# A change to a kernel

A Trainium2 kernel in Tile for eight cores. Each change is traced through the code before it is run; then its result is given, and at the end why.

## The inputs

From the reference program:

~~~python
kernel_name = 'mk_xattn_ffn_d1_seqx_r8_f7040b'
~~~

The reference program's inputs, by name, type and shape, before any split over the cores:

~~~text
x: bfloat16 [16, 128, 256]
ctx_2048: bfloat16 [16, 128, 256]
L0_xattn_Wq: bfloat16 [512, 256]
L0_xattn_Wk: bfloat16 [256, 64]
L0_xattn_Wv: bfloat16 [256, 64]
L0_xattn_Wsk: bfloat16 [256, 64]
L0_xattn_Wsv: bfloat16 [256, 64]
L0_xattn_Wo: bfloat16 [256, 256]
L0_ffn_w1: bfloat16 [1024, 256]
L0_ffn_w2: bfloat16 [256, 1024]
~~~

## The kernel

This version passes the check below.

~~~python
import ml_dtypes
import numpy as np
import concourse.bass as bass
import concourse.tile as tile
from concourse import mybir
from concourse.libnrt import CoreAddress, get_dma_mask_from_physical, logical_to_physical_core_id
ACT = mybir.ActivationFunctionType
ALU = mybir.AluOpType
ENG = mybir.EngineType
BF = mybir.dt.bfloat16
F16 = mybir.dt.float16
F32 = mybir.dt.float32
AX = mybir.AxisListType
EPS = 1e-5
MAGIC = 1536.0
NEG = -1.0e30
ALL = [list(range(8))]
def input_shard_spec():
    eight = ("core_a", "core_b", "hbm")
    return {
        "x": (eight, None, None),
        "ctx_2048": (eight, None, None),
        "L0_ffn_w1": (eight, None),
        "L0_ffn_w2": (None, eight),
    }
def _bias_table():
    kk = np.arange(32)[:, None]
    qq = np.arange(32)[None, :]
    def lane(delta, window):
        ok = (delta >= 0) & (delta < window)
        return delta, ok
    main = [lane(32 + qq - kk, 64), lane(32 + qq - kk, 32), lane(qq - kk, 64), lane(qq - kk, 32)]
    extra = [lane(qq - kk, 64), lane(qq - kk, 32), lane(64 + qq - kk, 64), lane(64 + qq - kk, 64)]
    out = np.zeros((128, 8, 3, 4, 32), np.float32)
    for h in range(32):
        slope = 2.0 ** (-8.0 * h / 32)
        for t, lanes in enumerate((main, main, extra)):
            for l, (delta, ok) in enumerate(lanes):
                r = 32 * ((l + (h // 4) % 2) % 4)
                out[r : r + 32, h // 4, t, h % 4] = np.where(ok, -slope * delta, NEG)
    return out.reshape(128, 3072).astype(ml_dtypes.bfloat16)
def kernel(tc, ins, outs):
    nc = tc.nc
    out = outs[0]
    x, ctxt = ins["x"], ins["ctx_2048"]
    bias_d = nc.inline_tensor(_bias_table(), name="bias_tab")
    ident_d = nc.inline_tensor(np.eye(128, dtype=np.float32).astype(ml_dtypes.bfloat16), name="ident_tab")
    gm = np.zeros((128, 4), np.float32)
    for p in range(128):
        gm[p, (p % 32) // 8] = 1.0 / np.sqrt(8.0)
    gmask_d = nc.inline_tensor(gm, name="gmask_tab")
    with (
        tc.sbuf_pool(name="const", bufs=1) as cp,
        tc.sbuf_pool(name="work", bufs=2) as wp,
        tc.sbuf_pool(name="pexp", bufs=8) as pp,
        tc.psum_pool(name="psum", bufs=1) as ps_pool,
    ):
        def bank(shape, dtype, name, b):
            return ps_pool.tile(shape, dtype, name=name, offset=2048 * b)
        xs = cp.tile([128, 2, 256], BF, name="xs")
        cs = cp.tile([128, 2, 256], BF, name="cs")
        wq = cp.tile([128, 4, 256], BF, name="wq")
        wk = cp.tile([128, 2, 2, 64], BF, name="wk")
        wv = cp.tile([128, 2, 2, 64], BF, name="wv")
        wo = cp.tile([128, 2, 256], BF, name="wo")
        woc = cp.tile([128, 2, 257], BF, name="woc")
        ws = cp.tile([128, 2, 256], BF, name="ws")
        bt = cp.tile([128, 8, 3, 128], BF, name="bt")
        idb = cp.tile([128, 128], BF, name="idb")
        idh = cp.tile([128, 128], F16, name="idh")
        gmask = cp.tile([128, 4], F32, name="gmask")
        mhalf = cp.tile([128, 4], F32, name="mhalf")
        ones = cp.tile([128, 128], F32, name="ones")
        warm = cp.tile([128, 512], BF, name="warm")
        dummy = cp.tile([128, 1], F32, name="dummy")
        wkx = cp.tile([128, 2, 2, 8, 4, 8], BF, name="wkx")
        vt = [cp.tile([128, 6, 8, 32], BF, name=f"vt{b}") for b in range(2)]
        atc = cp.tile([128, 2, 2, 128], BF, name="atc")
        atx = [cp.tile([128, 2, 128], BF, name=f"atx{b}") for b in range(2)]
        kt = [cp.tile([128, 2, 4, 2, 32], BF, name=f"kt{b}") for b in range(2)]
        kx = [cp.tile([128, 2, 3, 128], BF, name=f"kx{b}") for b in range(2)]
        qb = [cp.tile([128, 2, 4, 128], BF, name=f"qb{b}") for b in range(2)]
        pv = [bank([128, 2, 4, 32], F32, "pv0", 6), None]
        ss = cp.tile([128, 2], F32, name="ss")
        rs = cp.tile([128, 8, 2], F32, name="rs")
        wt_mine = cp.tile([128, 4, 128], BF, name="wt_mine")
        wt = cp.tile([128, 8, 4, 128], BF, name="wt")
        mine = [cp.tile([128, 256], BF, name=f"mine{b}") for b in range(2)]
        ev = [cp.tile([128, 8, 256], BF, name=f"ev{b}") for b in range(2)]
        irms = cp.tile([128, 2], F32, name="irms")
        rms = cp.tile([128, 2], F32, name="rms")
        V, S, G, T = nc.vector, nc.scalar, nc.gpsimd, nc.tensor
        with (
            tc.manual_schedule(engines={ENG.PE, ENG.Activation, ENG.DVE, ENG.Pool, ENG.SP}),
            tc.collective(
                replica_groups=ALL, shared_outs=[rs[:], wt[:], ev[0][:], ev[1][:]], sems=4
            ) as cc,
        ):
            sem_ss, sem_wt, sem_0, sem_1 = cc.sems
            btv = bias_d[:, :].rearrange("p (h t c) -> p h t c", h=8, t=3)
            nc.sync.dma_start(out=xs[:], in_=x.rearrange("b t d -> t b d"))
            S.dma_start(out=cs[:], in_=ctxt.rearrange("b t d -> t b d"))
            nc.sync.dma_start(out=idb[:], in_=ident_d[:, :])
            S.dma_start(out=wk[:, 0], in_=ins["L0_xattn_Wsk"].rearrange("(k p) c -> p k c", p=128))
            nc.sync.dma_start(out=wk[:, 1], in_=ins["L0_xattn_Wk"].rearrange("(k p) c -> p k c", p=128))
            nc.sync.dma_start(out=wq[:], in_=ins["L0_xattn_Wq"].rearrange("(k p) c -> p k c", p=128))
            nc.sync.dma_start(out=gmask[:], in_=gmask_d[:, :])
            nc.sync.dma_start(out=bt[:, 0:2], in_=btv[:, 0:2])
            nc.sync.dma_start(out=ws[:, 0], in_=ins["L0_ffn_w1"][:, :])
            nc.sync.dma_start(
                out=ws[:, 1].rearrange("p (k f) -> p k f", k=2),
                in_=ins["L0_ffn_w2"].rearrange("(k p) f -> p k f", p=128),
            )
            nc.sync.dma_start(out=wv[:, 0], in_=ins["L0_xattn_Wsv"].rearrange("(k p) c -> p k c", p=128))
            nc.sync.dma_start(out=wv[:, 1], in_=ins["L0_xattn_Wv"].rearrange("(k p) c -> p k c", p=128))
            nc.sync.dma_start(out=bt[:, 2:8], in_=btv[:, 2:8])
            nc.sync.dma_start(out=wo[:], in_=ins["L0_xattn_Wo"].rearrange("(k p) c -> p k c", p=128))
            V.memset(warm[:].bitcast(F32), 0.0)
            V.memset(dummy[:], 0.0)
            for b in range(2):
                V.memset(vt[b][:].rearrange("p t h d -> p (t h d)").bitcast(F32), 0.0)
            S.activation(out=dummy[:], in_=dummy[:], func=ACT.Exp)
            G.memset(mhalf[:, 0:2], -0.5)
            G.memset(mhalf[:, 2:4], 0.5)
            G.memset(ones[:], 1.0)
            blocks = (1, 2, 3, 0, 2, 3)
            cols = [16 * (i % 2) for i in blocks]
            def init_v(b):
                for ty, lo, n in ((0, 0, 4), (1, 0, 4), (2, 0, 4), (3, 0, 2), (4, 3, 1), (5, 2, 1)):
                    for l in range(lo, lo + n) if n < 4 else (None,):
                        r = slice(0, 128) if l is None else slice(32 * l, 32 * l + 32)
                        G.memset(vt[b][r, ty, :, cols[ty] + 8 : cols[ty] + 9], 1.0)
            G.memset(kx[0][:], 0.0)
            init_v(0)
            def expand_k(s, eng):
                eng(
                    out=wkx[:, s].rearrange("p k h g d -> p (k h) g d"),
                    in_=wk[:, s].rearrange("p k (h d) -> p (k h) d", d=8).unsqueeze(2).broadcast_to([128, 16, 4, 8]),
                )
            expand_k(0, S.copy)
            def wake(n, bk):
                t = bank([128, 512], F32, f"wake{wake.n}", bk)
                wake.n += 1
                for _ in range(n):
                    T.matmul(t[:], warm[:, 0:128], warm[:], start=True, stop=True, skip_group_check=True)
            wake.n = 0
            wake(6, 2)
            mvs, ves, rstd, xn, xc = [], [], [], [], []
            for b in range(2):
                st = wp.tile([128, V.BN_STATS_DIM], F32, name=f"st{b}")
                mv = cp.tile([128, 3], F32, name=f"mv{b}")
                V.bn_stats(out=st[:], in_=xs[:, b])
                V.bn_aggr(out=mv[:, 0:2], in_=st[:])
                V.tensor_scalar(out=mv[:, 2:3], in0=mv[:, 1:2], scalar1=EPS, scalar2=None, op0=ALU.add)
                r = cp.tile([128, 1], F32, name=f"rstd{b}")
                G.tensor_tensor(out=r[:], in0=mv[:, 2:3], in1=mhalf[:, 0:1], op=ALU.pow)
                mvs.append(mv)
                rstd.append(r)
                xn.append(cp.tile([128, 256], BF, name=f"xn{b}"))
                xc.append(cp.tile([128, 256], F32, name=f"xc{b}"))
                if b == 0:
                    expand_k(1, G.tensor_copy)
            G.memset(kx[1][:], 0.0)
            init_v(1)
            tpc = bank([128, 4, 128], BF, "tpc", 4)
            for b in range(2):
                for c in range(2):
                    T.transpose(tpc[:, 2 * b + c], cs[:, b, c * 128 : c * 128 + 128], idb[:])
            S.copy(out=atc[:].rearrange("p b k t -> p (b k) t"), in_=tpc[:])
            wake(1, 2)
            def norm(b):
                V.tensor_scalar(
                    out=xn[b][:], in0=xs[:, b], scalar1=mvs[b][:, 0:1], scalar2=rstd[b][:, 0:1], op0=ALU.subtract, op1=ALU.mult
                )
                tp = bank([128, 2, 128], BF, f"tpx{b}", (5, 3)[b])
                for c in range(2):
                    T.transpose(tp[:, c], xn[b][:, c * 128 : c * 128 + 128], idb[:])
                V.tensor_copy(out=atx[b][:], in_=tp[:])
            def act(b, s, kc):
                return atc[:, b, kc] if s == 0 else atx[b][:, kc]
            kps, qps = {}, {}
            def proj_kq(b, ch):
                if b == 0 or ch == 0:
                    nch = 1 if b == 0 else 2
                    kt_ = bank([128, nch, 2, 128], F32, f"kp{b}{ch}", ((0, 4)[ch], 7)[b])
                    qt_ = bank([128, nch, 128], F32, f"qp{b}{ch}", ((1, 5)[ch], 4)[b])
                    for k in range(nch):
                        kps[b, ch + k] = kt_[:, k]
                        qps[b, ch + k] = qt_[:, k : k + 1]
                kp, qp = kps[b, ch], qps[b, ch]
                for s in range(2):
                    for kc in range(2):
                        T.matmul(
                            kp[:, s],
                            wkx[:, s, kc, 4 * ch : 4 * ch + 4].rearrange("p h g d -> p (h g d)"),
                            act(b, s, kc),
                            start=(kc == 0),
                            stop=(kc == 1),
                        )
                for kc in range(4):
                    T.matmul(
                        qp[:, 0], wq[:, kc, ch * 128 : ch * 128 + 128], act(b, kc // 2, kc % 2), start=(kc == 0), stop=(kc == 3)
                    )
            def evac_k(b, ch):
                S.copy(
                    out=kt[b][:, ch].rearrange("p c s k -> p s c k"),
                    in_=kps[b, ch].rearrange("p s (c k) -> p s c k", k=32),
                )
            def extra_k(b, chs):
                G.tensor_copy(out=kx[b][:, chs, 0, 0:64], in_=kt[b][:, chs, 0].rearrange("p h s k -> p h (s k)"))
                G.tensor_copy(out=kx[b][:, chs, 1, 96:128], in_=kt[b][:, chs, 0, 0])
                G.tensor_copy(out=kx[b][:, chs, 2, 64:96], in_=kt[b][:, chs, 1, 0])
            def evac_q(b, ch):
                V.tensor_tensor(
                    out=qb[b][:, ch],
                    in0=qps[b, ch].broadcast_to([128, 4, 128]),
                    in1=gmask[:].unsqueeze(2).broadcast_to([128, 4, 128]),
                    op=ALU.mult,
                )
            vps = {}
            def proj_v(b):
                vps[b] = vp = bank([128, 4, 64], F32, f"vp{b}", 5 - b)
                for i in range(4):
                    lanes = ((0, i), (1, i), (0, i + 1), (1, i + 1)) if i < 3 else ((0, 0), (1, 0), (0, 1), (0, 0))
                    for kc in range(2):
                        for l, (s, c) in enumerate(lanes):
                            T.matmul(
                                vp[32 * l : 32 * l + 32, i],
                                act(b, s, kc)[:, 32 * c : 32 * c + 32],
                                wv[:, s, kc],
                                start=(kc == 0),
                                stop=(kc == 1),
                                tile_position=(0, 32 * l),
                                skip_group_check=True,
                            )
            def evac_v(b):
                vp = vps[b]
                V.tensor_copy(
                    out=vt[b][:, 0:3:2, :, 16:24], in_=vp[:, 0:3:2].rearrange("p i (h d) -> p i h d", d=8)
                )
                V.tensor_copy(out=vt[b][:, 1, :, 0:8], in_=vp[:, 1].rearrange("p (h d) -> p h d", d=8))
                for ty, l, n in ((3, 0, 2), (4, 3, 1), (5, 2, 1)):
                    r = slice(32 * l, 32 * l + 32 * n)
                    V.tensor_copy(
                        out=vt[b][r, ty, :, cols[ty] : cols[ty] + 8], in_=vp[r, 3].rearrange("p (h d) -> p h d", d=8)
                    )
            pes = {}
            def scores(u):
                b, ch, jp = u // 4, (u // 2) % 2, u % 2
                ps = bank([128, 2, 512], F32, f"sc{u}", (2, 0)[u % 2])
                for jj in range(2):
                    hk = ch * 4 + jp * 2 + jj
                    for l in range(4):
                        k = 32 * ((l + jj) % 4)
                        src = bt[k : k + 32, hk]
                        T.matmul(
                            ps[32 * l : 32 * l + 32, jj],
                            idb[k : k + 32, k : k + 32],
                            bass.AP(src.tensor, src.offset, [src.ap[0], [128, 2], [128, 2], [1, 128]]),
                            start=True, stop=False, skip_group_check=True, tile_position=(k, 32 * l),
                        )
                for t in range(3):
                    for jj in range(2):
                        j = jp * 2 + jj
                        r = slice(32 * j, 32 * j + 32)
                        i = t + 1
                        T.matmul(
                            ps[:, jj, 128 * t : 128 * t + 128],
                            kt[b][r, ch, t : t + 2].rearrange("p c s k -> p (c s k)"),
                            qb[b][r, ch, :, 32 * i : 32 * i + 32],
                            start=False, stop=False, skip_group_check=True, tile_position=(32 * j, 0),
                        )
                for t, i in enumerate((0, 2, 3)):
                    for jj in range(2):
                        j = jp * 2 + jj
                        r = slice(32 * j, 32 * j + 32)
                        T.matmul(
                            ps[:, jj, 384:512],
                            kx[b][r, ch, t],
                            qb[b][r, ch, :, 32 * i : 32 * i + 32],
                            start=False, stop=(t == 2), skip_group_check=True, tile_position=(32 * j, 0),
                        )
                scps[u] = ps
                if u < 7:
                    exps(u)
            scps = {}
            def exps(u):
                ps = scps[u]
                pe = pp.tile([128, 2, 4, 128], BF, name="pe")
                S.activation(
                    out=pe[:].rearrange("p a b c -> p (a b c)"), in_=ps[:].rearrange("p a b -> p (a b)"), func=ACT.Exp
                )
                pes[u] = pe
            def values(u0):
                b, ch = u0 // 4, (u0 // 2) % 2
                pvt = pv[ch]
                for t in (0, 3, 1, 2, 4, 5):
                    for j in range(4):
                        T.matmul(
                            pvt[32 * j : 32 * j + 32, blocks[t] // 2].rearrange("p g q -> p (g q)"),
                            vt[b][:, t, ch * 4 + j],
                            pes[u0 + j // 2][:, j % 2, min(t, 3)],
                            start=(t in (0, 1)), stop=(t in (3, 5)), skip_group_check=True, tile_position=(0, 32 * j),
                        )
            ots = {}
            heads = {}
            def heads_a(b, ch):
                tq = wp.tile([128, 2, 4, 2, 16], F32, name="tq")
                V.transpose(
                    out=tq[:].rearrange("p t g s d -> p (t g s d)"), in_=pv[ch][:].rearrange("p t g q -> p (t g q)")
                )
                heads[b, ch] = [tq]
            def heads_b(b, ch):
                rc = wp.tile([128, 2, 2, 4, 1], F32, name="rc")
                V.reciprocal(
                    out=rc[:, :, :, :, 0], in_=heads[b, ch][0][:, :, :, :, 8].rearrange("p t g s -> p t s g")
                )
                heads[b, ch].append(rc)
            def heads_c(b, ch):
                tq, rc = heads[b, ch]
                on = wp.tile([128, 2, 2, 4, 8], BF, name="on")
                for t in range(2):
                    V.tensor_tensor(
                        out=on[:, t], in0=tq[:, t, :, :, 0:8].rearrange("p g s d -> p s g d"),
                        in1=rc[:, t].broadcast_to([128, 2, 4, 8]), op=ALU.mult,
                    )
                heads[b, ch].append(on)
            def heads_d(b, ch):
                ot = wp.tile([128, 128], BF, name=f"ot{ch}")
                V.transpose(out=ot[:], in_=heads[b, ch][2][:].rearrange("p t s g d -> p (t s g d)"))
                ots[b, ch] = ot
            def weights_sumsq():
                sq = wp.tile([128, 256], BF, name="sq")
                for w in range(2):
                    S.activation(out=sq[:], in_=ws[:, w], func=ACT.Square, accum_out=ss[:, w : w + 1])
                inc = cc.remote_dma_broadcast_einops(rs[:], ss[:], remote_sem=sem_ss, repeat="R p f -> S p R f")
                cc.wait_inc(sem_ss, inc, acquire=[rs[:]])
            ms = cp.tile([128, 2], F32, name="ms")
            tot = cp.tile([128, 2], F32, name="tot")
            def weights_sum():
                V.tensor_reduce(out=tot[:], in_=rs[:].rearrange("p r w -> p w r"), axis=AX.X, op=ALU.add)
            def weights_scale():
                tp = bank([128, 2], F32, "wtot", 4)
                T.matmul(tp[:], ones[:], tot[:], start=True, stop=True)
                V.tensor_scalar(out=ms[:], in0=tp[:], scalar1=1.0 / (1024 * 256), scalar2=EPS, op0=ALU.mult, op1=ALU.max)
                G.tensor_tensor(out=rms[:], in0=ms[:], in1=mhalf[:, 0:2], op=ALU.pow)
            wf = cp.tile([128, 4, 128], F16, name="wf")
            def weights_quant():
                for w in range(2):
                    G.tensor_scalar(
                        out=wf[:, 2 * w : 2 * w + 2].rearrange("p a b -> p (a b)"), in0=ws[:, w],
                        scalar1=rms[:, w : w + 1], scalar2=MAGIC, op0=ALU.mult, op1=ALU.add,
                    )
                G.tensor_tensor(out=irms[:], in0=ms[:], in1=mhalf[:, 2:4], op=ALU.pow)
            def weights_turn():
                wtr.append(bank([128, 4, 128], F16, "wtr", 5))
                for c in range(4):
                    T.transpose(wtr[0][:, c], wf[:, c], idh[:])
            wtr = []
            def weights_clip():
                tp = wtr[0]
                wc = wp.tile([128, 4, 128], F16, name="wc")
                V.tensor_scalar(out=wc[:], in0=tp[:], scalar1=MAGIC + 1.0, scalar2=MAGIC - 1.0, op0=ALU.min, op1=ALU.max)
                wtr.append(wc)
            def weights_share():
                wc = wtr[1]
                V.tensor_scalar(out=wt_mine[:], in0=wc[:], scalar1=-MAGIC, scalar2=None, op0=ALU.add)
                inc = cc.remote_dma_broadcast_einops(
                    wt[:].rearrange("p r c f -> p r (c f)"), wt_mine[:].rearrange("p c f -> p (c f)"),
                    remote_sem=sem_wt, repeat="R p f -> S p R f",
                )
                cc.wait_inc(sem_wt, inc, acquire=[wt[:]])
            wsum = cp.tile([128, 2], F32, name="wsum")
            def sum_wo():
                V.tensor_reduce(out=wsum[:], in_=wo[:], axis=AX.X, op=ALU.add)
            def center_wo():
                wneg = wp.tile([128, 2], F32, name="wneg")
                G.tensor_scalar(out=wneg[:], in0=wsum[:], scalar1=-1.0 / 256.0, scalar2=0.0, op0=ALU.mult, op1=ALU.add)
                for c in range(2):
                    G.tensor_scalar(
                        out=woc[:, c, 0:256], in0=wo[:, c], scalar1=wneg[:, c : c + 1], scalar2=1.0, op0=ALU.add, op1=ALU.mult
                    )
                    G.tensor_scalar(
                        out=woc[:, c, 256:257], in0=wneg[:, c : c + 1], scalar1=-1.0, scalar2=0.0, op0=ALU.mult, op1=ALU.add
                    )
            def center_x():
                for b in range(2):
                    nm = wp.tile([128, 1], F32, name="nm")
                    G.tensor_scalar(out=nm[:], in0=mvs[b][:, 0:1], scalar1=-1.0, scalar2=0.0, op0=ALU.mult, op1=ALU.add)
                    G.tensor_scalar(out=xc[b][:], in0=xs[:, b], scalar1=nm[:], scalar2=1.0, op0=ALU.add, op1=ALU.mult)
            st = [dict(), dict()]
            def project(b, bk):
                st[b]["yp"] = yp = bank([128, 257], F32, f"yp{b}", bk)
                for ch in range(2):
                    T.matmul(yp[:], ots[b, ch][:], woc[:, ch], start=(ch == 0), stop=(ch == 1))
            def residual(b):
                c = wp.tile([128, 256], F32, name="cx")
                V.tensor_tensor(out=c[:], in0=st[b]["yp"][:, 0:256], in1=xc[b][:], op=ALU.add)
                st[b]["c"] = c
            def row_max(b):
                sc = wp.tile([128, 4], F32, name="scal")
                V.tensor_reduce(out=sc[:, 0:1], in_=st[b]["c"][:], axis=AX.X, op=ALU.max, apply_absolute_value=True)
                st[b]["sc"] = sc
            def row_square(b):
                st[b]["vs"] = vs = wp.tile([128, 1], F32, name="vs")
                jk = wp.tile([128, 256], BF, name="jkv")
                S.activation(out=jk[:], in_=st[b]["c"][:], func=ACT.Square, accum_out=vs[:])
            def row_scale(b):
                sc = st[b]["sc"]
                V.tensor_scalar(
                    out=sc[:, 1:2], in0=sc[:, 0:1], scalar1=float(EPS * np.sqrt(EPS)), scalar2=1.0 / 127.0, op0=ALU.max, op1=ALU.mult
                )
            def row_quant(b):
                sc, c = st[b]["sc"], st[b]["c"]
                st[b]["uq"] = uq = wp.tile([128, 256], F16, name="uq")
                V.reciprocal(out=sc[:, 2:3], in_=sc[:, 1:2])
                V.tensor_scalar(out=uq[:], in0=c[:], scalar1=sc[:, 2:3], scalar2=MAGIC, op0=ALU.mult, op1=ALU.add)
            def row_rest(b):
                sc, vs = st[b]["sc"], st[b]["vs"]
                m1 = wp.tile([128, 1], F32, name="m1")
                V.tensor_tensor(out=m1[:], in0=st[b]["yp"][:, 256:257], in1=mvs[b][:, 0:1], op=ALU.add)
                hs = wp.tile([128, 4], F32, name="hs")
                G.tensor_scalar(out=hs[:, 1:2], in0=vs[:], scalar1=1.0 / 256.0, scalar2=EPS, op0=ALU.mult, op1=ALU.add)
                G.tensor_tensor(out=hs[:, 2:3], in0=hs[:, 1:2], in1=mhalf[:, 0:1], op=ALU.pow)
                G.tensor_tensor(out=hs[:, 0:1], in0=sc[:, 1:2], in1=irms[:, 0:1], op=ALU.mult)
                G.tensor_tensor(out=hs[:, 3:4], in0=hs[:, 0:1], in1=hs[:, 2:3], op=ALU.mult)
                x1 = wp.tile([128, 256], F32, name="x1")
                G.tensor_scalar(out=x1[:], in0=st[b]["c"][:], scalar1=m1[:], scalar2=1.0, op0=ALU.add, op1=ALU.mult)
                st[b].update(x1=x1, hs=hs)
            def turn(b, bk):
                st[b]["tp"] = tp = bank([128, 2, 128], F16, f"tpu{b}", bk)
                for k in range(2):
                    T.transpose(tp[:, k], st[b]["uq"][:, k * 128 : k * 128 + 128], idh[:])
            def turn_evac(b, eng):
                st[b]["uqt"] = uqt = wp.tile([128, 2, 128], BF, name="uqt")
                if eng is V:
                    V.tensor_scalar(out=uqt[:], in0=st[b]["tp"][:], scalar1=-MAGIC, scalar2=None, op0=ALU.add)
                else:
                    S.activation(out=uqt[:], in_=st[b]["tp"][:], func=ACT.Copy, bias=-MAGIC)
            def ffn_b(b, bk):
                uqt = st[b]["uqt"]
                st[b]["hp"] = []
                for hf in range(2):
                    hp = bank([128, 512], F32, f"hp{b}{hf}", bk[hf])
                    for c in range(2):
                        T.matmul(hp[:], uqt[:, c], wt[:, 4 * hf : 4 * hf + 4, c], start=(c == 0), stop=(c == 1))
                    st[b]["hp"].append(hp)
            def gelu(b):
                hg = wp.tile([128, 1024], F32, name="hg")
                for hf in range(2):
                    S.activation(
                        out=hg[:, 512 * hf : 512 * hf + 512], in_=st[b]["hp"][hf][:], func=ACT.Gelu, scale=st[b]["hs"][:, 3:4]
                    )
                st[b]["hg"] = hg
            def absmax_a(b, hf, eng=V):
                if hf == 0:
                    st[b]["hm"] = wp.tile([128, 3], F32, name="hm")
                eng.tensor_reduce(
                    out=st[b]["hm"][:, hf : hf + 1], in_=st[b]["hg"][:, 512 * hf : 512 * hf + 512], axis=AX.X, op=ALU.max,
                    apply_absolute_value=True,
                )
            def absmax_b(b):
                hm = st[b]["hm"]
                st[b]["s2"] = s2 = wp.tile([128, 3], F32, name="s2")
                V.tensor_scalar(out=hm[:, 2:3], in0=hm[:, 0:1], scalar1=hm[:, 1:2], scalar2=EPS, op0=ALU.max, op1=ALU.max)
                V.tensor_scalar(out=s2[:, 0:1], in0=hm[:, 2:3], scalar1=1.0 / 127.0, scalar2=None, op0=ALU.mult)
                V.reciprocal(out=s2[:, 1:2], in_=s2[:, 0:1])
            def requant(b, parts):
                hg, s2 = st[b]["hg"], st[b]["s2"]
                st[b]["hq"] = hq = wp.tile([128, 1024], F16, name="hq")
                for eng, lo, hi in parts:
                    if eng is S:
                        S.activation(out=hq[:, lo:hi], in_=hg[:, lo:hi], func=ACT.Copy, scale=s2[:, 1:2], bias=MAGIC)
                    else:
                        eng.tensor_scalar(
                            out=hq[:, lo:hi], in0=hg[:, lo:hi], scalar1=s2[:, 1:2], scalar2=MAGIC, op0=ALU.mult, op1=ALU.add
                        )
                G.tensor_tensor(out=s2[:, 2:3], in0=s2[:, 0:1], in1=irms[:, 1:2], op=ALU.mult)
            def turn_h(b, bk):
                tps = []
                for hf in range(2):
                    tp = bank([128, 4, 128], F16, f"tph{b}{hf}", bk[hf])
                    for f in range(4):
                        T.transpose(tp[:, f], st[b]["hq"][:, (4 * hf + f) * 128 : (4 * hf + f) * 128 + 128], idh[:])
                    tps.append(tp)
                st[b]["tps"] = tps
            def hq_evac(b, engs):
                st[b]["hqt"] = hqt = wp.tile([128, 8, 128], BF, name="hqt")
                for hf in range(2):
                    if engs[hf] is V:
                        V.tensor_scalar(
                            out=hqt[:, 4 * hf : 4 * hf + 4], in0=st[b]["tps"][hf][:], scalar1=-MAGIC, scalar2=None, op0=ALU.add
                        )
                    else:
                        S.activation(out=hqt[:, 4 * hf : 4 * hf + 4], in_=st[b]["tps"][hf][:], func=ACT.Copy, bias=-MAGIC)
            def ffn_c(b, bk):
                st[b]["fp"] = fp = bank([128, 256], F32, f"fp{b}", bk)
                for f in range(8):
                    T.matmul(fp[:], st[b]["hqt"][:, f], wt[:, f, 2:4], start=(f == 0), stop=(f == 7))
            def result(b):
                V.scalar_tensor_tensor(
                    out=mine[b][:], in0=st[b]["fp"][:], scalar=st[b]["s2"][:, 2:3], in1=st[b]["x1"][:], op0=ALU.mult, op1=ALU.add
                )
            ov = out.rearrange("(r b) t d -> b t r d", r=8)
            def send(b):
                sem = (sem_0, sem_1)[b]
                for arm in tc.SwitchCoreId([ENG.Pool, ENG.SP], n=256):
                    rank = arm.logical % 8
                    cores = [logical_to_physical_core_id(arm.logical - rank + r, arm.node_id_4) for r in range(8)]
                    masks = [get_dma_mask_from_physical(c, cores[0]) for c in cores]
                    if rank:
                        root = CoreAddress.from_physical(cores[0])
                        cc.remote_dma(
                            ev[b][:, rank], mine[b][:], remote_sem=sem, pid=root.pnc, routing_id=root.rid,
                            dma_engine_mask=masks[rank],
                        )
                    else:
                        nc.sync.dma_start(out=ov[b][:, 0], in_=mine[b][:])
                        cc.wait_inc(sem, sum(bin(m).count("1") for m in masks[1:]), acquire=[ev[b][:]])
                        nc.sync.dma_start(out=ov[b][:, 1:8], in_=ev[b][:, 1:8])
            norm(0)
            proj_kq(0, 0)
            norm(1)
            evac_k(0, 0)
            extra_k(0, slice(0, 1))
            evac_q(0, 0)
            proj_kq(0, 1)
            evac_k(0, 1)
            extra_k(0, slice(1, 2))
            evac_q(0, 1)
            weights_sumsq()
            G.tensor_copy(out=idh[:], in_=idb[:])
            scores(0)
            scores(1)
            weights_sum()
            sum_wo()
            weights_scale()
            proj_v(0)
            evac_v(0)
            weights_quant()
            scores(2)
            proj_kq(1, 0)
            proj_kq(1, 1)
            evac_k(1, 0)
            evac_k(1, 1)
            extra_k(1, slice(0, 2))
            center_wo()
            evac_q(1, 0)
            evac_q(1, 1)
            pv[1] = bank([128, 2, 4, 32], F32, "pv1", 7)
            scores(3)
            values(0)
            weights_turn()
            heads_a(0, 0)
            weights_clip()
            heads_b(0, 0)
            weights_share()
            center_x()
            heads_c(0, 0)
            scores(4)
            values(2)
            heads_d(0, 0)
            scores(5)
            heads_a(0, 1)
            heads_b(0, 1)
            heads_c(0, 1)
            heads_d(0, 1)
            proj_v(1)
            scores(6)
            evac_v(1)
            project(0, 5)
            residual(0)
            scores(7)
            row_square(0)
            exps(7)
            row_max(0)
            S.activation(out=dummy[:], in_=dummy[:], func=ACT.Gelu)
            values(4)
            row_scale(0)
            row_quant(0)
            turn(0, 4)
            heads_a(1, 0)
            turn_evac(0, V)
            heads_b(1, 0)
            values(6)
            heads_c(1, 0)
            row_rest(0)
            ffn_b(0, (4, 5))
            heads_a(1, 1)
            heads_d(1, 0)
            heads_b(1, 1)
            heads_c(1, 1)
            heads_d(1, 1)
            project(1, 0)
            gelu(0)
            absmax_a(0, 0)
            residual(1)
            row_max(1)
            row_square(1)
            row_scale(1)
            row_quant(1)
            wake(2, 2)
            turn(1, 1)
            turn_evac(1, S)
            absmax_a(0, 1)
            row_rest(1)
            absmax_b(0)
            requant(0, ((G, 0, 448), (V, 448, 1024)))
            ffn_b(1, (2, 3))
            gelu(1)
            turn_h(0, (4, 5))
            hq_evac(0, (V, S))
            ffn_c(0, 6)
            absmax_a(1, 0)
            absmax_a(1, 1)
            absmax_b(1)
            result(0)
            requant(1, ((V, 0, 576), (S, 576, 1024)))
            send(0)
            turn_h(1, (0, 1))
            hq_evac(1, (V, S))
            ffn_c(1, 7)
            result(1)
            send(1)
~~~

## The check

Each version is built for the chip and then run in the instruction-level simulator with its race detector on. The run must end, and the outputs must be finite and agree with the reference within bounds. A version can fail by a data race, a semaphore race, a deadlock, NaN or inf, wrong values, a read of memory that it has not written, or a refusal by the build. The simulator fills memory that was never written with NaN and refuses most reads of bytes that still belong to an earlier tile. Tile gives a tile its slot at its first write; tiles of one tag take their slots in the order in which the code first writes them, while other ready work may be reordered; a deadlock over slots is found when the kernel is built. The race detector takes semaphore waits and drains, with what follows from them, as order. Queue order serves between TensorE's matmuls and transposes, except in the row-tile case below; on another engine it does not order a compute instruction's write after an earlier compute instruction's read, whatever the distance. It also counts as data races, when nothing orders them, two engines on one PSUM bank and 32-partition quadrant, reads included; two matmuls from different row tiles of one tiling mode into one bank and quadrant; and two Pool instructions in which different Q7 cores both read or both write the same 16 partitions, the cores being counted from each operand's start partition. A wait on an engine's compute instruction covers its earlier compute instructions. Most reads of SBUF or PSUM bytes last written under another tensor's name are refused, padding included.

## Change 1, to the kernel above

~~~diff
--- before.py
+++ after.py
@@ -111,9 +111,10 @@
                 out=ws[:, 1].rearrange("p (k f) -> p k f", k=2),
                 in_=ins["L0_ffn_w2"].rearrange("(k p) f -> p k f", p=128),
             )
+            nc.sync.dma_start(out=bt[:, 2:4], in_=btv[:, 2:4])
             nc.sync.dma_start(out=wv[:, 0], in_=ins["L0_xattn_Wsv"].rearrange("(k p) c -> p k c", p=128))
             nc.sync.dma_start(out=wv[:, 1], in_=ins["L0_xattn_Wv"].rearrange("(k p) c -> p k c", p=128))
-            nc.sync.dma_start(out=bt[:, 2:8], in_=btv[:, 2:8])
+            nc.sync.dma_start(out=bt[:, 4:8], in_=btv[:, 4:8])
             nc.sync.dma_start(out=wo[:], in_=ins["L0_xattn_Wo"].rearrange("(k p) c -> p k c", p=128))
             V.memset(warm[:].bitcast(F32), 0.0)
             V.memset(dummy[:], 0.0)
@@ -145,7 +146,7 @@
                     T.matmul(t[:], warm[:, 0:128], warm[:], start=True, stop=True, skip_group_check=True)
             wake.n = 0
             wake(6, 2)
-            mvs, ves, rstd, xn, xc = [], [], [], [], []
+            mvs, rstd, xn, xc, xh = [], [], [], [], []
             for b in range(2):
                 st = wp.tile([128, V.BN_STATS_DIM], F32, name=f"st{b}")
                 mv = cp.tile([128, 3], F32, name=f"mv{b}")
@@ -157,11 +158,10 @@
                 mvs.append(mv)
                 rstd.append(r)
                 xn.append(cp.tile([128, 256], BF, name=f"xn{b}"))
-                xc.append(cp.tile([128, 256], F32, name=f"xc{b}"))
+                xc.append(cp.tile([128, 257], F32, name=f"xc{b}"))
+                xh.append(cp.tile([128, 2, 257], BF, name=f"xh{b}"))
                 if b == 0:
                     expand_k(1, G.tensor_copy)
-            G.memset(kx[1][:], 0.0)
-            init_v(1)
             tpc = bank([128, 4, 128], BF, "tpc", 4)
             for b in range(2):
                 for c in range(2):
@@ -316,11 +316,11 @@
                     out=rc[:, :, :, :, 0], in_=heads[b, ch][0][:, :, :, :, 8].rearrange("p t g s -> p t s g")
                 )
                 heads[b, ch].append(rc)
-            def heads_c(b, ch):
+            def heads_c(b, ch, eng=V):
                 tq, rc = heads[b, ch]
                 on = wp.tile([128, 2, 2, 4, 8], BF, name="on")
                 for t in range(2):
-                    V.tensor_tensor(
+                    eng.tensor_tensor(
                         out=on[:, t], in0=tq[:, t, :, :, 0:8].rearrange("p g s d -> p s g d"),
                         in1=rc[:, t].broadcast_to([128, 2, 4, 8]), op=ALU.mult,
                     )
@@ -332,7 +332,11 @@
             def weights_sumsq():
                 sq = wp.tile([128, 256], BF, name="sq")
                 for w in range(2):
-                    S.activation(out=sq[:], in_=ws[:, w], func=ACT.Square, accum_out=ss[:, w : w + 1])
+                    V.tensor_tensor_reduce(
+                        out=sq[:], in0=ws[:, w], in1=ws[:, w], scale=1.0, scalar=0.0, op0=ALU.mult, op1=ALU.add,
+                        accum_out=ss[:, w : w + 1],
+                    )
+            def weights_gather():
                 inc = cc.remote_dma_broadcast_einops(rs[:], ss[:], remote_sem=sem_ss, repeat="R p f -> S p R f")
                 cc.wait_inc(sem_ss, inc, acquire=[rs[:]])
             ms = cp.tile([128, 2], F32, name="ms")
@@ -383,50 +387,51 @@
                     G.tensor_scalar(
                         out=woc[:, c, 256:257], in0=wneg[:, c : c + 1], scalar1=-1.0, scalar2=0.0, op0=ALU.mult, op1=ALU.add
                     )
-            def center_x():
-                for b in range(2):
-                    nm = wp.tile([128, 1], F32, name="nm")
-                    G.tensor_scalar(out=nm[:], in0=mvs[b][:, 0:1], scalar1=-1.0, scalar2=0.0, op0=ALU.mult, op1=ALU.add)
-                    G.tensor_scalar(out=xc[b][:], in0=xs[:, b], scalar1=nm[:], scalar2=1.0, op0=ALU.add, op1=ALU.mult)
+            def center_x(b):
+                nm = wp.tile([128, 1], F32, name="nm")
+                G.tensor_scalar(out=nm[:], in0=mvs[b][:, 0:1], scalar1=-1.0, scalar2=0.0, op0=ALU.mult, op1=ALU.add)
+                G.tensor_copy(out=xc[b][:, 256:257], in_=mvs[b][:, 0:1])
+                G.tensor_scalar(out=xc[b][:, 0:256], in0=xs[:, b], scalar1=nm[:], scalar2=1.0, op0=ALU.add, op1=ALU.mult)
+                G.tensor_copy(out=xh[b][:, 0], in_=xc[b][:])
+            def center_low(b):
+                G.tensor_tensor(out=xh[b][:, 1], in0=xc[b][:], in1=xh[b][:, 0], op=ALU.subtract)
             st = [dict(), dict()]
-            def project(b, bk):
+            def project_x(b, bk):
                 st[b]["yp"] = yp = bank([128, 257], F32, f"yp{b}", bk)
+                for k in range(2):
+                    T.matmul(yp[:], idb[:], xh[b][:, k], start=(k == 0), stop=False)
+            def project(b):
                 for ch in range(2):
-                    T.matmul(yp[:], ots[b, ch][:], woc[:, ch], start=(ch == 0), stop=(ch == 1))
-            def residual(b):
-                c = wp.tile([128, 256], F32, name="cx")
-                V.tensor_tensor(out=c[:], in0=st[b]["yp"][:, 0:256], in1=xc[b][:], op=ALU.add)
-                st[b]["c"] = c
+                    T.matmul(st[b]["yp"][:], ots[b, ch][:], woc[:, ch], start=False, stop=(ch == 1))
             def row_max(b):
-                sc = wp.tile([128, 4], F32, name="scal")
-                V.tensor_reduce(out=sc[:, 0:1], in_=st[b]["c"][:], axis=AX.X, op=ALU.max, apply_absolute_value=True)
-                st[b]["sc"] = sc
-            def row_square(b):
-                st[b]["vs"] = vs = wp.tile([128, 1], F32, name="vs")
-                jk = wp.tile([128, 256], BF, name="jkv")
-                S.activation(out=jk[:], in_=st[b]["c"][:], func=ACT.Square, accum_out=vs[:])
+                st[b]["c"] = c = st[b]["yp"][:, 0:256]
+                st[b]["sc"] = sc = wp.tile([128, 4], F32, name="scal")
+                V.tensor_reduce(out=sc[:, 0:1], in_=c, axis=AX.X, op=ALU.max, apply_absolute_value=True)
             def row_scale(b):
                 sc = st[b]["sc"]
                 V.tensor_scalar(
                     out=sc[:, 1:2], in0=sc[:, 0:1], scalar1=float(EPS * np.sqrt(EPS)), scalar2=1.0 / 127.0, op0=ALU.max, op1=ALU.mult
                 )
             def row_quant(b):
-                sc, c = st[b]["sc"], st[b]["c"]
+                sc = st[b]["sc"]
                 st[b]["uq"] = uq = wp.tile([128, 256], F16, name="uq")
                 V.reciprocal(out=sc[:, 2:3], in_=sc[:, 1:2])
-                V.tensor_scalar(out=uq[:], in0=c[:], scalar1=sc[:, 2:3], scalar2=MAGIC, op0=ALU.mult, op1=ALU.add)
-            def row_rest(b):
-                sc, vs = st[b]["sc"], st[b]["vs"]
-                m1 = wp.tile([128, 1], F32, name="m1")
-                V.tensor_tensor(out=m1[:], in0=st[b]["yp"][:, 256:257], in1=mvs[b][:, 0:1], op=ALU.add)
+                V.tensor_scalar(out=uq[:], in0=st[b]["c"], scalar1=sc[:, 2:3], scalar2=MAGIC, op0=ALU.mult, op1=ALU.add)
+            def row_square(b):
+                vs = wp.tile([128, 1], F32, name="vs")
+                jk = wp.tile([128, 256], BF, name="jkv")
+                S.activation(out=jk[:], in_=st[b]["c"], func=ACT.Square, accum_out=vs[:])
                 hs = wp.tile([128, 4], F32, name="hs")
                 G.tensor_scalar(out=hs[:, 1:2], in0=vs[:], scalar1=1.0 / 256.0, scalar2=EPS, op0=ALU.mult, op1=ALU.add)
                 G.tensor_tensor(out=hs[:, 2:3], in0=hs[:, 1:2], in1=mhalf[:, 0:1], op=ALU.pow)
-                G.tensor_tensor(out=hs[:, 0:1], in0=sc[:, 1:2], in1=irms[:, 0:1], op=ALU.mult)
+                G.tensor_tensor(out=hs[:, 0:1], in0=st[b]["sc"][:, 1:2], in1=irms[:, 0:1], op=ALU.mult)
                 G.tensor_tensor(out=hs[:, 3:4], in0=hs[:, 0:1], in1=hs[:, 2:3], op=ALU.mult)
-                x1 = wp.tile([128, 256], F32, name="x1")
-                G.tensor_scalar(out=x1[:], in0=st[b]["c"][:], scalar1=m1[:], scalar2=1.0, op0=ALU.add, op1=ALU.mult)
-                st[b].update(x1=x1, hs=hs)
+                st[b]["hs"] = hs
+            def row_keep(b):
+                m1 = wp.tile([128, 1], F32, name="m1")
+                S.copy(out=m1[:], in_=st[b]["yp"][:, 256:257])
+                st[b]["x1"] = x1 = wp.tile([128, 256], F32, name="x1")
+                S.activation(out=x1[:], in_=st[b]["c"], func=ACT.Identity, bias=m1[:])
             def turn(b, bk):
                 st[b]["tp"] = tp = bank([128, 2, 128], F16, f"tpu{b}", bk)
                 for k in range(2):
@@ -520,25 +525,29 @@
                         nc.sync.dma_start(out=ov[b][:, 1:8], in_=ev[b][:, 1:8])
             norm(0)
             proj_kq(0, 0)
-            norm(1)
             evac_k(0, 0)
             extra_k(0, slice(0, 1))
             evac_q(0, 0)
             proj_kq(0, 1)
+            norm(1)
             evac_k(0, 1)
             extra_k(0, slice(1, 2))
             evac_q(0, 1)
+            center_x(0)
             weights_sumsq()
+            weights_gather()
+            center_low(0)
             G.tensor_copy(out=idh[:], in_=idb[:])
             scores(0)
             scores(1)
+            G.memset(kx[1][:], 0.0)
+            sum_wo()
             weights_sum()
-            sum_wo()
-            weights_scale()
             proj_v(0)
             evac_v(0)
+            scores(2)
+            weights_scale()
             weights_quant()
-            scores(2)
             proj_kq(1, 0)
             proj_kq(1, 1)
             evac_k(1, 0)
@@ -555,7 +564,9 @@
             weights_clip()
             heads_b(0, 0)
             weights_share()
-            center_x()
+            init_v(1)
+            center_x(1)
+            center_low(1)
             heads_c(0, 0)
             scores(4)
             values(2)
@@ -568,42 +579,42 @@
             proj_v(1)
             scores(6)
             evac_v(1)
-            project(0, 5)
-            residual(0)
+            project_x(0, 5)
+            project(0)
             scores(7)
-            row_square(0)
             exps(7)
             row_max(0)
+            row_scale(0)
+            row_quant(0)
+            row_square(0)
             S.activation(out=dummy[:], in_=dummy[:], func=ACT.Gelu)
             values(4)
-            row_scale(0)
-            row_quant(0)
             turn(0, 4)
             heads_a(1, 0)
             turn_evac(0, V)
             heads_b(1, 0)
+            heads_c(1, 0, G)
             values(6)
-            heads_c(1, 0)
-            row_rest(0)
+            project_x(1, 1)
+            heads_a(1, 1)
+            heads_b(1, 1)
             ffn_b(0, (4, 5))
-            heads_a(1, 1)
+            heads_c(1, 1)
             heads_d(1, 0)
-            heads_b(1, 1)
-            heads_c(1, 1)
             heads_d(1, 1)
-            project(1, 0)
+            project(1)
             gelu(0)
             absmax_a(0, 0)
-            residual(1)
             row_max(1)
-            row_square(1)
             row_scale(1)
             row_quant(1)
-            wake(2, 2)
-            turn(1, 1)
+            row_square(1)
+            row_keep(0)
+            wake(4, 2)
+            turn(1, 0)
             turn_evac(1, S)
+            row_keep(1)
             absmax_a(0, 1)
-            row_rest(1)
             absmax_b(0)
             requant(0, ((G, 0, 448), (V, 448, 1024)))
             ffn_b(1, (2, 3))
~~~

### Trace

1. The hunks in order.
   - The `bt` load splits into 2:4 and 4:8, with 2:4 issued before `wv`.
   - `ves` goes, `xh` comes; `xc` widens to 257 columns.
   - `G.memset(kx[1])` and `init_v(1)` move later.
   - `heads_c` takes an engine.
   - `weights_sumsq` moves to VectorE, and `weights_gather` holds the broadcast (`sem_ss`).
   - `center_x` becomes per-b and also builds `xh`; `center_low` is new.
   - `project_x` opens the `yp` group with an identity matmul, and `project` continues it.
   - `residual` goes. `st[b]["c"]` becomes a view of PSUM `yp`.
   - `row_square` takes over `hs`. `row_keep` makes `m1` and `x1` on ScalarE from `yp`.
   - The order list changes: `yp0` sits in bank 5, `yp1` in bank 1, `tpu1` in bank 0, and `wake` runs 4 matmuls in bank 2.

2. The `bt` split: 0:2, 2:4 and 4:8 cover all eight heads once. `scores(0)` and `scores(1)` read hk 0..3, and `scores(2)` is the first to read hk 4. All are written. Closed.

3. Are the late fills before their readers and ahead of the partial writes? `G.memset(kx[1][:], 0.0)` is now after `scores(1)`, while `extra_k(1, slice(0, 2))` follows `evac_k(1, 1)`, so the zero comes first on the same Pool queue, and Tile adds the wait for overlapping writes. `init_v(1)` sits after `weights_share()`. `evac_v(1)` follows `scores(6)`, and `values(4)` is the first reader of `vt[1]`. The VectorE zero of `vt[1]` still runs at the top. The ones go to column `cols[ty] + 8` and the values to `cols[ty]` up to +8, so they stay disjoint. Closed.

4. `norm(1)` after `proj_kq(0, 1)`: `tpx1` is in bank 3, while `kp01` and `qp01` are in banks 4 and 5. `scores(0)` takes banks 2 and 3 afterwards, and `tpx1` has been copied to `atx[1]` by then. `atx[1]` is first read in `proj_kq(1, 0)`. Closed.

5. Sum of squares: `tensor_tensor_reduce` reads two SBUF inputs at partition 0, with an fp32 `accum_out`. `ss` is written in both columns before `weights_gather`. One broadcast and one `cc.wait_inc(sem_ss, inc, ...)` remain, so the semaphore count is unchanged. Closed.

6. `weights_scale` after `scores(2)`: `wtot` uses bank 4. `kp01` in bank 4 was read by `evac_k(0, 1)` before. `vp0` is in bank 5. `qp1` in bank 4 comes after `wtot` is read by `V.tensor_scalar`. `weights_quant` still follows `ms` and `rms`. Closed.

7. Is the high/low split whole? `xc[b][:, 256:257]` holds the mean and 0:256 holds x minus the mean. `xh[:, 0]` is the bf16 of `xc` and `xh[:, 1]` the bf16 of the rest. Two identity matmuls add them to `yp`, about 16 bits of mantissa. Column 256 gets the mean plus the `woc` column, which is the old `m1`. The sums match the removed `residual`. The Pool operands are all SBUF. Closed as to values.

8. The accumulation group: `project_x` uses start on k=0 only, and `project` uses start False with stop at ch 1. The Trainium skill's PSUM page says another `first_mm` in the same bank and quadrant clears the bits. For `yp1` in bank 1, between `project_x(1, 1)` and `project(1)` come `ffn_b(0, (4, 5))` and nothing in bank 1. `sc7` in banks 0 and 1 was read by `exps(7)` before. For `yp0` the two calls are adjacent. Closed.

9. `heads_c(1, 0, G)`: `tq`, `rc` and `on` are SBUF tiles on Pool. Tag `on` has two slots; `on` for (0, 1) was read by `heads_d(0, 1)` long before, and `on` for (1, 1) is the next one. Its slot held (0, 1). Closed.

10. `c` is now a PSUM view, so its readers fix the life of `yp`. For b=0: `project_x(0, 5)` allocates `bank([128, 257], F32, "yp0", 5)`, bytes 10240 to 11268 of each partition. The readers in code order are `row_max(0)` (VectorE), `row_quant(0)` (VectorE), `row_square(0)` (ScalarE) and `row_keep(0)` (ScalarE, twice: `S.copy(out=m1[:], in_=st[b]["yp"][:, 256:257])` and `S.activation(out=x1[:], in_=st[b]["c"], ...)`).

11. Does any tile take bank 5 between the first and the last of them? The order list after `values(6)` is: `project_x(1, 1)`, `heads_a(1, 1)`, `heads_b(1, 1)`, `ffn_b(0, (4, 5))`, …, `gelu(0)`, `absmax_a(0, 0)`, `row_max(1)`, `row_scale(1)`, `row_quant(1)`, `row_square(1)`, `row_keep(0)`. In `ffn_b`, hf=0 gives `hp00` in bank 4 and hf=1 gives `bank([128, 512], F32, "hp01", 5)`, bytes 10240 to 12288. That overlaps all of `yp0`, whose last reads come later in the code. Before the change `row_rest(0)`, the last reader of `yp0`, preceded `ffn_b(0, (4, 5))`.

12. What happens over that overlap? A tile is released after all its accessors, and `hp01` gets bank 5 at its first write, which needs `yp0` released. So the matmul of hf=1 waits on both ScalarE instructions of `row_keep(0)`. ScalarE is in the `manual_schedule` set, so its instructions follow the code's order, and `gelu(0)` is ahead of `row_keep(0)`. `gelu(0)` at hf=1 reads `st[0]["hp"][1]`, which is `hp01`. The chain is: `hp01` matmul needs `row_keep(0)`; `row_keep(0)` is behind `gelu(0)` on ScalarE; `gelu(0)` needs the `hp01` matmul. It is a closed loop.

13. Could `row_keep(0)` go ahead of `gelu(0)`? That needs reordering on ScalarE, and manual scheduling names `ENG.Activation`. TensorE is also held to the code's order: `project(1)` stands behind `ffn_b(0, ...)`, so `row_square(1)`, ahead of `row_keep(0)` on ScalarE, would itself wait for it through `yp1`. That second chain closes the loop as well, without `gelu(0)`.

14. Could the explicit `offset` let `hp01` overwrite without waiting? Then `row_keep(0)` would read bytes of another tile, a refused read. The rule on release by accessors and on slot deadlocks found at build points to the first form. The printed lines do not show the pool's code for offsets.

15. Is `yp1` hit alike? Bank 1 is next used by `turn_h(1, (0, 1))`, after `row_keep(1)`. `turn(1, 0)` uses bank 0 and `wake(4, 2)` bank 2, where `sc6` is long read. No loop there. `row_keep(1)` reads `yp1` on ScalarE and `row_quant(1)` on VectorE; Tile orders the same-bank pairs. Closed.

16. `gelu(0)` needs `hs` of b=0: `row_square(0)` writes it before, and `irms` was set in `weights_quant`. `result(0)` reads `x1` after `row_keep(0)`. These are consistent if the loop did not exist.

17. Weighing: the only failing place is bank 5, where `yp0` is still to be read by `row_keep(0)` when `hp01` wants the bank, and `row_keep(0)` stands behind `gelu(0)`, the reader of `hp01`. It does not depend on timing. The forecast is a slot deadlock reported at build; a refused stale read is the less likely form.

Verdict before the run: it deadlocks (chance of passing: 3 in 100).

### Result

The version deadlocked.

~~~text
concourse.bass_interp.DeadlockException: Deadlock detected!
Tile hp01_755 (needed by I-756, InstMatmult from kernel.py::451) is waiting for a slot of tag 'offset=10240 bytes=2048 bufs=1 align_bytes=32' of pool 'psum' (bufs=1); all of that tag's slots are held by yp0_642.
If the tiles on a line above must be live at the same time, raise bufs= for their tag or give some of them another tag.
If tiles on the same bytes must be live at the same time, give one of them other bytes, for example with offset= or a larger ring window.
Core 0, ins I-757, InstMatmult from kernel.py::451 deadlocked waiting for instruction I-756, InstMatmult from kernel.py::451 to start in instruction I-757
Core 0, ins I-765, InstMatmult from kernel.py::405 deadlocked waiting for instruction I-757, InstMatmult from kernel.py::451 to start in instruction I-765
Core 0, ins I-766, InstMatmult from kernel.py::405 deadlocked waiting for instruction I-765, InstMatmult from kernel.py::405 to start in instruction I-766
Core 0, ins I-769, InstActivation from kernel.py::456 deadlocked waiting for instruction I-757, InstMatmult from kernel.py::451 to complete in instruction I-769
Core 0, ins I-773, InstTensorReduce from kernel.py::409 deadlocked waiting for instruction I-766, InstMatmult from kernel.py::405 to complete in instruction I-773
Core 0, ins I-774, InstTensorScalarPtr from kernel.py::412 deadlocked waiting for instruction I-773, InstTensorReduce from kernel.py::409 to complete in instruction I-774
Core 0, ins I-776, InstReciprocal from kernel.py::418 deadlocked waiting for instruction I-774, InstTensorScalarPtr from kernel.py::412 to complete in instruction I-776
Core 0, ins I-777, InstTensorScalarPtr from kernel.py::419 deadlocked waiting for instruction I-766, InstMatmult from kernel.py::405 to complete in instruction I-777
Core 0, ins I-777, InstTensorScalarPtr from kernel.py::419 deadlocked waiting for instruction I-776, InstReciprocal from kernel.py::418 to complete in instruction I-777
[cut]
~~~

## Trying a fix

Steps 11 and 12 already found this fault: hp01_755 waits for the bank at offset=10240 held by yp0_642. I-756 is the first hp01 matmul, I-757 its successor, and I-769 is the gelu(0) activation that waits for I-757. The I-765 and I-766 lines match step 13.

~~~diff
--- before.py
+++ after.py
@@ -599,4 +599,5 @@
             heads_a(1, 1)
             heads_b(1, 1)
+            row_keep(0)
             ffn_b(0, (4, 5))
             heads_c(1, 1)
@@ -610,5 +611,4 @@
             row_quant(1)
             row_square(1)
-            row_keep(0)
             wake(4, 2)
             turn(1, 0)
~~~

Every reader of yp0 now precedes hp01 in the code, and on ScalarE row_keep(0) stands ahead of gelu(0) and behind only work that never needs hp01. The m1 and x1 tags still hold two tiles in two slots. yp1 in bank 1 is read out before turn_h(1, (0, 1)). The remaining risk is a race or a value fault that the deadlock hid, such as in the moved Pool work; the recount finds none. Chance of passing: 88 in 100.

The patched version passed the check.

The pass confirms that no wait loop remains with `row_keep(0)` ahead of `ffn_b(0, (4, 5))`; the patched version was not run on a chip. The patch cures the fault for the check and keeps the PSUM view and the banks. It gives up the late place of `row_keep(0)`: the matmuls into `hp01` and `gelu(0)` now come after its two ScalarE reads. A place directly after `row_square(0)` also stands before `hp01`.

## Why change 1 failed

By Tile's release rule, which the message does not print, a tile keeps its slot until its last accessor. Of overlapping tiles placed by offset, the first writes keep program order. Before the change, `row_rest(0)`, the last reader of `yp0`, was called before `ffn_b(0, (4, 5))`, and `residual` had put the sum of columns 0 to 255 and `xc` into SBUF, so no read of `yp0` stood behind `gelu(0)`.

On a chip. The build stops while the instructions are being ordered, so no program exists and nothing reaches a chip.

The trace in hindsight. The forecast was right. Steps 11 and 12 decided it, and step 13 added the second arm through `project(1)` and `row_square(1)`. The printed waits bear out its part through `project(1)`; the I-773 line is `row_max(1)`, which step 13 does not name, and `row_square(1)` is not among the printed lines. Step 14 rested on unseen pool code and left open whether an explicit offset waits or overwrites; the message settles that it waits. Steps 2 to 9, 15 and 16 were not reached by a run of the failing version. The patched version keeps the lines and banks that they name and moves only `row_keep(0)`.

To carry over. When a change turns an SBUF copy into a view of a PSUM tile, list the view's last readers in code order. Then check that no tile on overlapping bytes is first written before them in the code while an instruction ahead of them on their engine waits for that newer tile, directly or through work queued behind its first write.
